# A change to a kernel

A Trainium2 kernel in raw Bass. Each change is traced through the code before it is run; then its result is given, and at the end why.

## The inputs

The reference program's inputs, by name, type and shape:

~~~text
x: float32 [16, 128, 128]
ctx_1024: float32 [16, 128, 128]
L0_xattn_w_q: float32 [128, 128]
L0_xattn_b_q: float32 [128]
L0_xattn_w_k: float32 [128, 128]
L0_xattn_b_k: float32 [128]
L0_xattn_w_v: float32 [128, 128]
L0_xattn_b_v: float32 [128]
L0_xattn_w_out: float32 [128, 128]
L0_xattn_b_out: float32 [128]
L0_ffn_router_w: float32 [16, 128]
L0_ffn_router_b: float32 [16]
L0_ffn_expert_w: float32 [16, 128, 128]
L1_xattn_gamma_x: float32 [128]
L1_xattn_beta_x: float32 [128]
L1_xattn_gamma_l: float32 [128]
L1_xattn_beta_l: float32 [128]
L1_xattn_Wq: float32 [128, 512]
L1_xattn_Wkv: float32 [128, 1024]
L1_xattn_Wo: float32 [512, 128]
L1_ffn_Wqkv: float32 [6, 128, 3072]
L1_ffn_q_scale: float32 [6, 64]
L1_ffn_k_scale: float32 [6, 64]
L1_ffn_Wo: float32 [6, 1024, 128]
L1_ffn_ln_g: float32 [6, 128]
L1_ffn_ln_b: float32 [6, 128]
L1_ffn_W1: float32 [6, 128, 682]
L1_ffn_b1: float32 [6, 682]
L1_ffn_W2: float32 [6, 341, 128]
L1_ffn_b2: float32 [6, 128]
~~~

## The kernel

This version passes the check below. Parts that the changes do not touch are left out, as marked.

~~~python
from contextlib import ExitStack
import concourse.bass as bass
from concourse import mybir
F32 = mybir.dt.float32
BF16 = mybir.dt.bfloat16
F32R = mybir.dt.float32r
ALU = mybir.AluOpType
ACT = mybir.ActivationFunctionType
AX = mybir.AxisListType
B, S, D = 16, 128, 128
HALF = D // 2
UNITS = 4 * B
UNROLL = 8
LN_EPS = 1e-5
CREDIT = 1
A_HEADS, A_DIM = 16, 8
EXPERTS, TOP_K, MOE_EPS = 16, 6, 1e-10
C_HEADS, C_DIM = 8, 64
C_INNER = C_HEADS * C_DIM
# ... lines 20 to 25 stand in the diff
QK_SCALE = 8.0
MASKED = -1e30
K_IDENT, K_SHIFT, K_COS, K_SIN, K_COST, K_SINT, K_HEAD = 0, 128, 256, 384, 512, 640, 768
K_ALL = K_HEAD + A_HEADS
class Pipeline:
    def __init__(self, eng, stages, units, unroll, per_batch):
        self.eng, self.stages, self.units, self.unroll, self.per_batch = eng, stages, units, unroll, per_batch
        self.depth = max(skew for skew, _ in stages)
        assert self.depth <= unroll and units % unroll == 0 and unroll % per_batch == 0
    def slot(self, first_unit, first_batch, c):
        for skew, fn in self.stages:
            k = c - skew
            if isinstance(first_unit, int) and not 0 <= first_unit + k < self.units:
                continue
            fn(first_unit + k, first_batch + k // self.per_batch, k % self.unroll)
    def start(self, *slots):
        for c in slots:
            self.slot(0, 0, c)
    def steady(self):
        with self.eng.Fori(1, self.units // self.unroll) as i:
            for c in range(self.unroll):
                self.slot(i * self.unroll, i * (self.unroll // self.per_batch), c)
    def finish(self, *slots):
        for c in slots:
            self.slot(self.units, self.units // self.per_batch, c)
# ... lines 51 to 55 left out
def build(nc, t, out):
    with ExitStack() as ctx:
        def sb(name, shape, dt=F32):
            return ctx.enter_context(nc.sbuf_tensor(name, shape, dt))
        def sem(name):
            return ctx.enter_context(nc.semaphore(name))
        def upto(before, n):
            return before + (max(n, 0) if isinstance(n, int) else n) + CREDIT
        bank = ctx.enter_context(nc.psum_tensor("bank", [128, 8, 512], F32))
        X = sb("X", [128, B, D])
        Y = sb("Y", [128, B, D])
        early = sb("early", [128, 2 * B * D])
        CTX = early[:, 0:B * D].rearrange("p (b n) -> p b n", n=D)
        ew = early[:, B * D:].rearrange("p (e n) -> p e n", n=D)
        l_raw = early[:, 0:3 * L_INNER]
        const = sb("const", [128, K_ALL])
        ident = const[:, K_IDENT:K_IDENT + 128]
        shift_t = const[:, K_SHIFT:K_SHIFT + 128]
        cos_t = const[:, K_COST:K_COST + 128]
        sin_t = const[:, K_SINT:K_SINT + 128]
        head_of = const[:, K_HEAD:K_HEAD + A_HEADS]
# ... lines 77 to 82 stand in the diff
        peak = sb("peak", [128, 2, 4])
        rsum = sb("rsum", [128, 2, 4])
        o = sb("o", [128, 2, 256])
        ln_st = sb("ln_st", [128, 4, 6])
        ln_mv = sb("ln_mv", [128, 4, 2])
        ln_rs = sb("ln_rs", [128, 4])
        n1 = sb("n1", [128, 2, D])
        n2 = sb("n2", [128, 2, D])
        nx = sb("nx", [128, 2, D])
# ... lines 92 to 95 left out
        l_qkT = sb("l_qkT", [128, 2, 512])
        l_oT = sb("l_oT", [128, 2, 8, 128])
        wa_raw = l_sq[:].rearrange("p (k n) -> p k n", n=D)
        waT = sb("waT", [128, 4, D])
        a_bq = sb("a_bq", [128, 1])
        a_bk = sb("a_bk", [128, 1])
# ... lines 102 to 113 stand in the diff
        rb = sb("rb", [128, EXPERTS])
        m_st = sb("m_st", [128, B, 6])
        m_mv = sb("m_mv", [128, B, 2])
        m_rs = sb("m_rs", [128, B])
# ... lines 118 to 128 left out
        m_acc = sb("m_acc", [128, 2, D])
# ... lines 130 to 133 left out
        c_wo = l_qkT[:, 0].rearrange("p (c n) -> p c n", n=D)
        c_x = sb("c_x", [128, 2, D])
        c_g = sb("c_g", [128, 4])
        c_kvT = l_qkT[:, 1].rearrange("p (a b n) -> p a b n", a=2, b=2)
# ... lines 138 to 142 left out
        l_wo = sb("l_wo", [128, L_INNER // 128, D])
        l_sc = sb("l_sc", [128, LAYERS, 2, L_DIM])
        l_tab = sb("l_tab", [128, LAYERS, 2, 2, L_DIM])
        xin = sb("xin", [128, 2, D])
        xsT = sb("xsT", [128, 2, 128])
        l_rot = sb("l_rot", [128, 2, 2, 512])
# ... lines 149 to 155 stand in the diff
        f_b1 = sb("f_b1", [128, 2, len(CHUNKS)])
        f_b2 = sb("f_b2", [128, D])
        f_st = sb("f_st", [128, 4, 6])
        f_mv = sb("f_mv", [128, 4, 2])
        f_rs = sb("f_rs", [128, 4])
        f_n = sb("f_n", [128, 4, D])
        f_nT = sb("f_nT", [128, 2, 512])
        f_ge = sb("f_ge", [128, 2, 512])
        f_h = sb("f_h", [128, 2, len(CHUNKS), 512])
        m_n = f_nT[:].rearrange("p g (a n) -> p g a n", a=4)
        m_mix = f_h[:, :, 0:2].rearrange("p j k (e n) -> p j (k e) n", n=D)
# ... lines 167 to 172 stand in the diff
        summed, stored = sem("summed"), sem("stored")
        stage_all = []
        def stage_sems(prefix, names):
            made = {n: sem(prefix + n) for n in names.split()}
            stage_all.extend(made.values())
            return made
        core = "s_done peaked sub_done exp_done turned probT_done pv_done rsum_done o_done "
        a = stage_sems("a_", core + "stats ln_stat pool_ln ln_rstd n_done x_turned xT_done proj qk_done v_done "
                 "km_done o_turned oT_done out_done biased res_done")
        m = stage_sems("m_", "stats ln_stat pool_ln ln_rstd n_done turned xT_done logits shifted exp_done g_chain "
                 "gate_done g_copied x_copied low_done high_done scaled mixed sum_chain summed res_done")
        c = stage_sems("c_", core + "stats ln_stat pool_ln ln_rstd n1_done stats2 ln_stat2 pool_ln2 ln_rstd2 n_done "
                 "x_turned kvT_done v_proj v_done qk_proj rot_done evac_done rope_done o_turned oT_done out_done "
                 "res_done y_copied y_stats y_stat y_pool y_rstd y_done")
        l = stage_sems("l_", core + "w_high_done w_split xin_done "
                 "x_turned xs_done x_high_done x_split qk_proj v_proj rot_done sq_done ss_done floored rn_done "
                 "add_done qk_done qk_turned qkT_done v_done o_turned oT_done out_done res_done")
        f = stage_sems("f_", "xs stats stat pool_st rstd n_done turned nT_done hidden gelu_done h_done out_mm yb_done "
                 "y_done")
        block = ctx.enter_context(nc.Block())
        def apart(eng):
            eng.sem_inc(passed[eng.engine], 1)
# ... lines 195 to 197 left out
        def _(sp):
            sp.dma_start(const[:], t["const"]).then_inc(ld_const, 16)
            sp.dma_start(X[:], t["x"].rearrange("b s d -> s b d")).then_inc(ld_x, 16)
            for k, n in enumerate(("w_q", "w_k", "w_v", "w_out")):
                sp.dma_start(wa_raw[:, k, :], t["L0_xattn_" + n]).then_inc(ld_a, 16)
            sp.dma_start(CTX, t["ctx_1024"].rearrange("b s d -> s b d")).then_inc(ld_ctx, 16)
            for dst, n in ((a_bq, "b_q"), (a_bk, "b_k")):
                sp.dma_start(dst[:], t["L0_xattn_" + n].rearrange("(p a) -> p a", a=1)).then_inc(ld_a, 16)
            for dst, n in ((a_bv, "b_v"), (a_bo, "b_out")):
                sp.dma_start(dst[:], t["L0_xattn_" + n].partition_broadcast(128)).then_inc(ld_a, 16)
            sp.dma_start(rw_raw[:], t["L0_ffn_router_w"]).then_inc(ld_m, 16)
            sp.dma_start(rb[:], t["L0_ffn_router_b"].partition_broadcast(128)).then_inc(ld_m, 16)
            sp.dma_start(ew, t["L0_ffn_expert_w"].rearrange("e h d -> h e d")).then_inc(ld_m, 16)
            sp.dma_start(cbf[:], t["const_bf"]).then_inc(ld_c, 16)
            sp.dma_start(c_wq, t["L1_xattn_Wq"]).then_inc(ld_c, 16)
            sp.dma_start(c_wkv, t["L1_xattn_Wkv"]).then_inc(ld_c, 16)
            heads = "p (h s n) -> p h s n"
            for s in range(2):
                sp.dma_start(c_wks.rearrange(heads, s=2, n=C_DIM // 2)[:, :, s],
# ... lines 217 to 250 stand in the diff
            sp.wait_ge(stored, 64)
        FW_DMAS = 5 + 2 * len(CHUNKS) + 1
        @block.gpsimd
        def _(pool):
# ... lines 255 to 261 stand in the diff
            def rstd(dst, var, chain, n, done):
                apart(pool)
                pool.tensor_scalar(dst, var, LN_EPS, None, ALU.add).then_inc(chain, 1)
                pool.wait_ge(chain, upto(0, n + 1))
                pool.tensor_tensor(dst, dst, minus_half[:, 0:dst.shape[1]], ALU.pow).then_inc(done, 1)
# ... lines 267 to 270 left out
            def a_mask_k(u, b, j):
# ... lines 272 to 274 left out
                pool.tensor_tensor(a_km[:, j % 2], a_k[:, j // 4, None, :].broadcast_to([128, 4, 128]),
                                   head_of[:, 4 * g:4 * g + 4, None].broadcast_to([128, 4, 128]),
                                   ALU.mult).then_inc(a["km_done"], 1)
# ... lines 278 to 285 left out
            def m_sum(u, b, j):
# ... lines 287 to 295 left out
                pool.tensor_tensor(m_acc[:, j], mix[:, 0:D], mix[:, D:2 * D], ALU.add).then_inc(m["summed"], 1)
# ... lines 297 to 328 left out
            def attention(ly):
                ub = ly * UNITS
                def l_norm(u, b, j):
# ... lines 332 to 340 left out
                    pool.tensor_tensor(v, v, l_rn[:, k, :, None].broadcast_to([128, 8, L_DIM]),
                                       ALU.mult).then_inc(l["qk_done"], 1)
# ... lines 343 to 362 left out
            first = attention(0)
# ... lines 364 to 371 left out
        def _(pe):
            def turn(s, base, u, j):
                pe.wait_ge(s["exp_done"], upto(base, u + 1))
                pe.wait_ge(s["probT_done"], upto(base, u))
                for h in range(4):
                    ins = pe.transpose(bank[:, 5, h * 128:(h + 1) * 128], prob[:, j % 2, h * 128:(h + 1) * 128],
                                       ident)
                ins.then_inc(s["turned"], 1)
# ... lines 380 to 461 left out
            def c_turn_x(u, b, j):
                if j % 4 == 0:
# ... lines 464 to 467 left out
                    pe.transpose(bank[:, 2, 128:256], n2[:, k], ident).then_inc(c["x_turned"], 1)
            def c_values(u, b, j):
                tile = j % 4
                if tile < 2:
                    pe.wait_ge(c["kvT_done"], upto(0, b + 1))
                    pe.wait_ge(c["v_done"], upto(0, b * 2 + tile))
# ... lines 474 to 485 left out
            def c_scores(u, b, j):
                pe.wait_ge(c["evac_done"], upto(0, u + 1))
                pe.wait_ge(c["rope_done"], upto(0, u + 1))
                pe.wait_ge(c["sub_done"], upto(0, u))
# ... lines 490 to 493 left out
            def c_pv(u, b, j):
                pe.wait_ge(c["probT_done"], upto(0, u + 1))
                pe.wait_ge(c["v_done"], upto(0, b * 2 + 2))
                pe.wait_ge(c["o_done"], upto(0, u))
# ... lines 498 to 503 left out
                ins.then_inc(c["pv_done"], 1)
            def c_turn_o(u, b, j):
                pe.wait_ge(c["o_done"], upto(0, u + 1))
                pe.wait_ge(c["oT_done"], upto(0, u))
                pe.wait_ge(c["res_done"], upto(0, b))
                pe.transpose(bank[:, 7, 0:128], o[:, j % 2, 0:128], ident).then_inc(c["o_turned"], 1)
            def c_output(u, b, j):
                if j % 4 == 3:
# ... lines 512 to 514 left out
                    ins.then_inc(c["out_done"], 1)
# ... lines 516 to 519 left out
            def attention(ly):
                ub, bb = ly * UNITS, ly * B
                def l_turn_x(u, b, j):
                    if j % 4 == 0:
# ... lines 524 to 527 left out
                        pe.transpose(bank[:, 7, 384:512], xin[:, j // 4], ident).then_inc(l["x_turned"], 1)
                def l_project(u, b, j):
# ... lines 530 to 538 left out
                    pe.wait_ge(l["v_done"], upto(ub, u))
# ... lines 540 to 543 left out
                def l_turn_qk(u, b, j):
                    pe.wait_ge(l["qk_done"], upto(ub, u + 1))
                    pe.wait_ge(l["qkT_done"], upto(ub, u))
                    for n in range(4):
# ... lines 548 to 576 stand in the diff
                    pe.wait_ge(l["o_done"], upto(ub, u + 1))
                    pe.wait_ge(l["oT_done"], upto(ub, u))
                    pe.wait_ge(l["res_done"], upto(bb, b))
                    turned = b + (r + 6) // 4 + 1
                    if isinstance(turned, int):
                        turned = min(turned, B)
                    pe.wait_ge(l["xs_done"], upto(bb * 2, turned * 2))
                    for p in range(2):
                        ins = pe.transpose(bank[:, 7, p * 128:(p + 1) * 128], o[:, j % 2, p * 128:(p + 1) * 128],
                                           ident)
                    ins.then_inc(l["o_turned"], 1)
                def l_output(u, b, j):
                    if j % 4 == 3:
                        pe.wait_ge(l["oT_done"], upto(ub, u + 1))
                        turned = b + 3
                        if isinstance(turned, int):
                            turned = min(turned, B)
                        pe.wait_ge(l["xs_done"], upto(bb * 2, turned * 2))
                        for p in range(8):
# ... lines 596 to 604 stand in the diff
                    v = bank[:, 1, :].rearrange("p (a n) -> p a n", a=4)
                    yg = Y[:, 4 * g:4 * g + 4, :]
                    pe.wait_ge(l["res_done"], upto(0, ly * B + 4 * g + 4))
                    if g == 0:
                        pe.wait_ge(l["v_done"], upto(ub, UNITS))
                    else:
                        pe.wait_ge(f["n_done"], upto(0, fb + g))
                    pe.matmul(v[:, :, 0:HALF], ident, yg[:, :, 0:HALF], start=True, stop=True)
                    pe.matmul(v[:, :, HALF:], shift_t, yg[:, :, HALF:], start=True, stop=True).then_inc(f["xs"], 1)
                def f_turn(g):
                    pe.wait_ge(f["n_done"], upto(0, fb + g + 1))
                    if g == 0:
                        pe.wait_ge(l["qkT_done"], upto(ub, UNITS))
# ... lines 618 to 620 left out
                    ins.then_inc(f["turned"], 1)
                def f_hidden(g, k):
                    c0, n = CHUNKS[k]
# ... lines 624 to 626 left out
                    if i == 0:
                        pe.wait_ge(l["sub_done"], upto(ub, UNITS))
                    if i == 1:
                        pe.wait_ge(l["probT_done"], upto(ub, UNITS))
                        pe.wait_ge(l["o_done"], upto(ub, UNITS))
                    at = 3 + i % 2 * 2
# ... lines 633 to 635 left out
                def f_out(g):
# ... lines 637 to 639 left out
                    pe.wait_ge(f["y_done"], upto(0, fb + g))
# ... lines 641 to 648 left out
            def rest_of_layer(ly, att, nxt):
# ... lines 650 to 654 left out
                pe.wait_ge(ld_fw, (ly + 1) * (16 * FW_DMAS))
# ... lines 656 to 661 left out
                for g in range(4):
                    if g > 0:
                        hidden(g, 0)
                    if g == 3 and nxt is not None:
                        pe.wait_ge(l["w_split"], upto(0, (ly + 2) * W_CHUNKS))
                        pe.wait_ge(ld_lw, (ly + 2) * 16)
# ... lines 668 to 675 left out
                    if g == 2 and nxt is not None:
                        pe.wait_ge(f["y_done"], upto(0, ly * 4 + 2))
# ... lines 678 to 680 left out
                        shift(g + 2)
                if nxt is not None:
                    nxt.start(3)
                output(3)
# ... lines 685 to 690 stand in the diff
            pe.wait_ge(c["res_done"], upto(0, B - 1))
            first.start(0)
            pe.wait_ge(l["w_split"], upto(0, W_CHUNKS))
            pe.wait_ge(c["evac_done"], upto(0, UNITS))
            pe.wait_ge(c["v_done"], upto(0, 2 * B))
            first.start(1)
            pe.wait_ge(l["xs_done"], upto(0, 2))
            second.finish(4)
            first.start(2)
            second.finish(5, 6)
            pe.wait_ge(c["oT_done"], upto(0, UNITS))
            pe.wait_ge(c["res_done"], upto(0, B))
            pe.wait_ge(ld_lw, 16)
            first.start(*range(3, UNROLL))
            with pe.Fori(0, LAYERS - 1) as ly:
# ... lines 706 to 708 left out
        def _(act):
            def exp(s, base, u, j, scale):
                act.wait_ge(s["sub_done"], upto(base, u + 1))
                act.wait_ge(s["turned"], upto(base, u - 1))
                act.activation(prob[:, j % 2, :], sm[:, j % 2, :], ACT.Exp, scale=scale).then_inc(s["exp_done"], 1)
            def copy_prob(s, base, u, j):
                act.wait_ge(s["turned"], upto(base, u + 1))
                act.wait_ge(s["pv_done"], upto(base, u - 1))
                act.activation(probT[:, j % 2, :], bank[:, 5, :], ACT.Copy).then_inc(s["probT_done"], 1)
# ... lines 718 to 721 left out
            act.activation(rwT[:], bank[:, 1, 0:EXPERTS], ACT.Copy).then_inc(w_copied, 1)
# ... lines 723 to 737 left out
            def a_copy_o(u, b, j):
                if j % 4 == 3:
                    act.wait_ge(a["o_turned"], upto(0, b + 1))
                    act.wait_ge(a["out_done"], upto(0, b))
                    act.activation(a_oT[:, j // 4], bank[:, 7, 0:128], ACT.Copy).then_inc(a["oT_done"], 1)
# ... lines 743 to 745 left out
            for g in range(4):
                act.wait_ge(m["turned"], upto(0, g + 1))
# ... lines 748 to 750 left out
            def m_copy_x(u, b, j):
                act.wait_ge(m["high_done"], upto(0, b - 1))
                act.activation(m_x[:, j], one(m_xT, b), ACT.Copy).then_inc(m["x_copied"], 1)
            def m_scale(u, b, j):
# ... lines 755 to 757 left out
                for e in range(EXPERTS // 2):
                    y = bank[:, 4 * j + e // 4, e % 4 * D:(e % 4 + 1) * D]
                    if e == 0:
                        ins = act.activation(m_mix[:, j, e], y, ACT.Identity, bias=m_g[:, j, EXPERTS:],
                                             scale=m_g[:, j, e:e + 1])
# ... lines 763 to 765 left out
            def m_exp(u, b, j):
                if isinstance(b, int) and b == 0:
                    act.wait_ge(m["shifted"], upto(0, 1))
                    act.activation(m_e[:].rearrange("p b e -> p (b e)"), m_lg[:].rearrange("p b e -> p (b e)"), ACT.Exp)\
                       .then_inc(m["exp_done"], 1)
            drive(act, [(0, m_copy_x), (0, m_exp), (1, m_scale)], B, 2, 1)
            act.wait_ge(ld_c, 16 * 10)
            def c_copy_x(u, b, j):
                if j % 4 == 0:
# ... lines 775 to 778 left out
                    for tile in range(2):
                        ins = act.activation(c_kvT[:, k, tile], bank[:, 2, tile * 128:(tile + 1) * 128], ACT.Identity,
                                             bias=c_g[:, 2 * tile + 1:2 * tile + 2],
                                             scale=c_g[:, 2 * tile:2 * tile + 1])
                    ins.then_inc(c["kvT_done"], 1)
            def c_copy_v(u, b, j):
                tile = j % 4
                if tile < 2:
                    act.wait_ge(c["v_proj"], upto(0, b * 2 + tile + 1))
                    act.wait_ge(c["pv_done"], upto(0, u - tile - 4))
                    act.activation(c_v[:, j // 4, tile, :, 0:C_DIM],
                                   bank[:, 1, :].rearrange("p (h n) -> p h n", n=C_DIM), ACT.Copy)\
                       .then_inc(c["v_done"], 1)
            def c_copy_qk(u, b, j):
# ... lines 793 to 796 left out
                act.activation(c_k[:, j % 2, 128:256], bank[:, 0, 256:384], ACT.Copy).then_inc(c["evac_done"], 1)
            def c_copy_o(u, b, j):
                act.wait_ge(c["o_turned"], upto(0, u + 1))
                act.wait_ge(c["out_done"], upto(0, b))
                act.activation(c_oT[:, j // 4, j % 4], bank[:, 7, 0:128], ACT.Copy).then_inc(c["oT_done"], 1)
            second = Pipeline(act, [(3, c_copy_x), (4, c_copy_qk), (4, c_copy_v),
                                    (6, lambda u, b, j: copy_prob(c, 0, u, j)), (7, c_copy_o),
                                    (5, lambda u, b, j: exp(c, 0, u, j, 1.0))], UNITS, UNROLL, 4)
            second.start(*range(UNROLL))
            second.steady()
            def attention(ly):
                ub, bb = ly * UNITS, ly * B
                def l_copy_x(u, b, j):
                    if j % 4 == 0:
                        k = j // 4
                        act.wait_ge(l["x_turned"], upto(bb, b + 1))
                        act.wait_ge(l["x_split"], upto(bb, b - 1))
                        act.activation(xsT[0:HALF, k], bank[0:HALF, 7, 384:512], ACT.Copy).then_inc(l["xs_done"], 1)
                        act.activation(xsT[HALF:, k, 1:], bank[HALF:, 7, 384:511], ACT.Copy).then_inc(l["xs_done"], 1)
# ... lines 816 to 826 stand in the diff
                    act.wait_ge(l["ss_done"], upto(ub, u))
                    act.activation(l_sq[:], bank[:, 0, :], ACT.Square).then_inc(l["sq_done"], 1)
                def l_copy_qk(u, b, j):
                    act.wait_ge(l["qk_turned"], upto(ub, u + 1))
                    act.wait_ge(l["s_done"], upto(ub, u - 1))
                    act.activation(l_qkT[:, j % 2], bank[:, 2, :], ACT.Copy).then_inc(l["qkT_done"], 1)
                def l_copy_o(u, b, j):
                    g = j % 4
                    act.wait_ge(l["o_turned"], upto(ub, u + 1))
# ... lines 836 to 844 stand in the diff
                    act.wait_ge(f["turned"], upto(0, fb + g + 1))
                    act.wait_ge(f["hidden"], upto(ly * 12, 3 * (g - 1)))
                    act.activation(f_nT[:, g % 2], bank[:, 2, :], ACT.Identity, bias=f_g[:, 1:2],
                                   scale=f_g[:, 0:1]).then_inc(f["nT_done"], 1)
                def f_gelu(g, k):
# ... lines 850 to 853 left out
                    act.activation(f_ge[0:n, i % 2], bank[0:n, 3 + i % 2 * 2, :], ACT.Gelu,
                                   bias=f_b1[0:n, 1, k:k + 1]).then_inc(f["gelu_done"], 1)
                return f_copy_n, f_gelu
            def rest_of_layer(ly, att, nxt):
# ... lines 858 to 860 left out
                act.wait_ge(ld_fw, (ly + 1) * (16 * FW_DMAS))
# ... lines 862 to 865 left out
                for g in range(4):
# ... lines 867 to 876 left out
                    if g < 3 and nxt is not None:
                        act.wait_ge(ld_raw, (ly + 2) * 16)
                        act.wait_ge(l["v_proj"], upto(0, (ly + 1) * UNITS))
# ... lines 880 to 885 left out
            def high_weights(ly, piece):
                at = slice(512 * piece, 512 * piece + 512)
                act.activation(w_high[:, at], l_raw[:, at], ACT.Copy).then_inc(l["w_high_done"], 1)
            first = attention(0)
            second.finish(0)
            act.wait_ge(ld_raw, 16)
# ... lines 892 to 899 left out
            first.start(*range(3, UNROLL))
            with act.Fori(0, LAYERS - 1) as ly:
                rest_of_layer(ly, attention(ly), attention(ly + 1))
            rest_of_layer(LAYERS - 1, attention(LAYERS - 1), None)
        @block.vector
        def _(dve):
            def normalise(dst, src, k, done):
                dve.tensor_scalar(dst, src, ln_mv[:, k, 0:1], ln_rs[:, k:k + 1], ALU.subtract, ALU.mult)\
                   .then_inc(done, 1)
            def find_peaks(s, base, u, j, scores, blocks):
                dve.wait_ge(s["s_done"], upto(base, u + 1))
                dve.tensor_reduce(peak[:, j % 2, 0:blocks], scores, AX.X, ALU.max).then_inc(s["peaked"], 1)
            def subtract_peaks(s, base, u, j, scores):
                k, (_, p, q, w) = j % 2, scores.shape
# ... lines 914 to 920 stand in the diff
                subtract_peaks(s, base, u, j, scores)
            def invert_sums(s, base, u, j, heads, width):
                ov = bank[:, 6, 0:heads * (width + 1)].rearrange("p (h n) -> p h n", h=heads)
                dve.wait_ge(s["pv_done"], upto(base, u + 1))
                dve.reciprocal(rsum[:, j % 2, 0:heads], ov[:, :, width]).then_inc(s["rsum_done"], 1)
            def divide(s, base, u, j, heads, width, dst):
                ov = bank[:, 6, 0:heads * (width + 1)].rearrange("p (h n) -> p h n", h=heads)
                dve.wait_ge(s["rsum_done"], upto(base, u + 1))
                dve.tensor_tensor(dst, ov[:, :, 0:width], rsum[:, j % 2, 0:heads, None]
                                  .broadcast_to([128, heads, width]), ALU.mult).then_inc(s["o_done"], 1)
# ... lines 931 to 946 left out
            def a_values(u, b, j):
                if j % 4 == 0:
                    dve.wait_ge(a["proj"], upto(0, b + 1))
                    dve.wait_ge(a["pv_done"], upto(0, u - 4))
                    dve.tensor_tensor(a_v[:, j // 4, :, 0:A_DIM],
                                      bank[:, 1, 0:128].rearrange("p (h n) -> p h n", n=A_DIM),
                                      a_bv[:].rearrange("p (h n) -> p h n", n=A_DIM), ALU.add).then_inc(a["v_done"], 1)
# ... lines 954 to 965 left out
            def a_residual(u, b, j):
                if j % 4 == 3:
                    k = j // 4
                    dve.wait_ge(a["out_done"], upto(0, b + 1))
# ... lines 970 to 986 left out
            def m_norm(g):
                dve.wait_ge(m["ln_rstd"], upto(0, g + 1))
                dve.wait_ge(m["turned"], upto(0, g - 1))
# ... lines 990 to 1048 left out
            def m_mix_in(u, b, j):
# ... lines 1050 to 1052 left out
                half = EXPERTS // 2
# ... lines 1054 to 1088 left out
            def c_rotate(u, b, j):
# ... lines 1090 to 1092 left out
                dve.tensor_tensor(c_r[:, k, 1], bank[:, 0, 384:512], sin_t, ALU.mult).then_inc(c["rot_done"], 1)
# ... lines 1094 to 1102 left out
            def c_residual(u, b, j):
                if j % 4 == 3:
                    k = j // 4
                    dve.wait_ge(c["out_done"], upto(0, b + 1))
                    dve.tensor_tensor(one(X, b), one(X, b), bank[:, 7, 128:256], ALU.add).then_inc(c["res_done"], 1)
                    dve.wait_ge(c["res_done"], upto(0, b + 1))
                    dve.tensor_scalar(c_x[:, k], one(X, b), 1.0, None, ALU.mult).then_inc(c["y_copied"], 1)
# ... lines 1110 to 1122 left out
            def attention(ly):
# ... lines 1124 to 1126 left out
                def l_copy_in(u, b, j):
                    if j % 4 == 0:
                        dve.wait_ge(l["x_turned"], upto(bb, b - 1))
                        dve.tensor_scalar(xin[:, j // 4], one(Y, b), 1.0, None, ALU.mult).then_inc(l["xin_done"], 1)
                def l_split_x(u, b, j):
# ... lines 1132 to 1136 left out
                def l_rotate(u, b, j):
# ... lines 1138 to 1140 left out
                    shape = [128, 2, 4, L_DIM]
                    dve.tensor_tensor(l_rot[:, k, 0].rearrange("p (q h n) -> p q h n", q=2, h=4),
                                      bank[:, 0, :].rearrange("p (q h n) -> p q h n", q=2, h=4),
                                      table(0)[:, :, None, :].broadcast_to(shape), ALU.mult)
                    shape = [128, 2, 4, 2, L_DIM // 2]
                    dve.tensor_tensor(
                        l_rot[:, k, 1].rearrange("p (q h s n) -> p q h s n", q=2, h=4, s=2),
                        bank[:, 0, :].rearrange("p (q h s n) -> p q h s n", q=2, h=4, s=2)[:, :, :, ::-1, :],
                        table(1).rearrange("p q (s n) -> p q s n", s=2)[:, :, None].broadcast_to(shape),
                        ALU.mult).then_inc(l["rot_done"], 1)
                def l_sum_squares(u, b, j):
                    k = j % 2
                    dve.wait_ge(l["sq_done"], upto(ub, u + 1))
# ... lines 1154 to 1177 stand in the diff
                    dve.wait_ge(f["xs"], upto(0, fb + g + 1))
                    v = bank[:, 1, :].rearrange("p (a n) -> p a n", a=4)
                    apart(dve)
                    for q in range(4):
# ... lines 1182 to 1184 left out
                    apart(dve)
# ... lines 1186 to 1188 left out
                def f_norm(g):
                    v = bank[:, 1, :].rearrange("p (a n) -> p a n", a=4)
                    dve.wait_ge(f["rstd"], upto(0, fb + g + 1))
                    dve.wait_ge(f["turned"], upto(0, fb + g))
# ... lines 1193 to 1196 left out
                def f_gated(g, k):
# ... lines 1198 to 1201 left out
                    dve.scalar_tensor_tensor(f_h[0:n, g % 2, k], bank[0:n, 4 + i % 2 * 2, :], f_b1[0:n, 0, k:k + 1],
                                             f_ge[0:n, i % 2], ALU.add, ALU.mult).then_inc(f["h_done"], 1)
                def f_residual(g):
# ... lines 1205 to 1207 left out
                    dve.tensor_tensor(yg, yg, bank[:, 7, :], ALU.add).then_inc(f["y_done"], 1)
                return f_stats, f_norm, f_gated, f_residual
            def rest_of_layer(ly, att, nxt):
# ... lines 1211 to 1217 left out
                dve.wait_ge(ld_fw, (ly + 1) * (16 * FW_DMAS))
# ... lines 1219 to 1221 left out
                for g in range(4):
# ... lines 1223 to 1234 left out
                    if g == 2 and nxt is not None:
                        dve.wait_ge(f["y_done"], upto(0, ly * 4 + 1))
# ... lines 1237 to 1249 left out
                else:
                    dve.wait_ge(f["y_done"], upto(0, ly * 4 + 4))
                    nxt.start(4, 5, 6, 7)
            def add_up(g):
                s = slice(4 * g, 4 * g + 4)
                dve.wait_ge(f["y_done"], upto(0, (LAYERS - 1) * 4 + g + 1))
                dve.tensor_tensor(X[:, s, :], X[:, s, :], Y[:, s, :], ALU.add).then_inc(summed, 1)
            def low_weights(ly, piece):
                at = slice(512 * piece, 512 * piece + 512)
# ... lines 1259 to 1261 left out
            first = attention(0)
# ... lines 1263 to 1283 left out
def constants():
# ... lines 1285 to 1290 left out
    half = np.arange(0, L_DIM, 2, dtype=f)
# ... lines 1292 to 1296 left out
    scale = base[None, :] ** ((t - S // 2) / f(WINDOW // 2))[:, None]
    scale = np.concatenate([scale, scale], -1)
# ... lines 1299 to 1325 left out
~~~

## The check

Each version is built for the chip and then run in the instruction-level simulator with its race detector on. The run must end, and the outputs must be finite and agree with the reference within bounds. A version can fail by a data race, a semaphore race, a deadlock, NaN or inf, wrong values, a read of memory that it has not written, or a refusal by the build. The simulator fills memory that was never written with NaN and refuses most reads of bytes that still belong to an earlier tile.

## Change 1, to the kernel above

~~~diff
--- before.py
+++ after.py
@@ -20,6 +20,9 @@
 LAYERS, L_HEADS, L_DIM, WINDOW = 6, 16, 64, 32
 L_INNER = L_HEADS * L_DIM
 W_CHUNKS = 3 * L_INNER // 512
+BAND = 2 * WINDOW
+PV_AT = (256, 256)
+WINDOWS = S // WINDOW
 PIECES = ((0, 1), (2, 3, 4), (5,))
 FF = int(D * 4 * 2 / 3)
 CHUNKS = [(c, min(128, FF - c)) for c in range(0, FF, 128)]
@@ -77,6 +80,7 @@
         cbf = sb("cbf", [128, 384], BF16)
         ident_bf, mask_bf = cbf[:, 0:128], cbf[:, 128:384]
         minus_half = sb("minus_half", [128, 8])
+        l_mask = sb("l_mask", [128, 2 * BAND], BF16)
         sm = sb("sm", [128, 2, 512])
         prob = sb("prob", [128, 2, 512])
         probT = sb("probT", [128, 2, 512])
@@ -102,12 +106,13 @@
         a_bv = sb("a_bv", [128, D])
         a_bo = sb("a_bo", [128, D])
         xcT = sb("xcT", [128, 2, 2, 128])
-        a_q = sb("a_q", [128, 2, 128])
-        a_k = sb("a_k", [128, 2, 128])
-        a_km = sb("a_km", [128, 2, 4, 128])
+        stash = sb("stash", [128, 2 * 2 * 4 * 2 * (L_DIM + 1)])
+        a_km = stash[:, 0:1024].rearrange("p (k h n) -> p k h n", k=2, h=4)
+        l_v2, l_v3 = (stash[:, 1040 * k:1040 * (k + 1)].rearrange("p (b u r n) -> p b u r n", b=2, u=4, r=2)
+                      for k in range(2))
+        a_q, a_k, a_o, a_oT = (stash[:, 1040 + 256 * k:1296 + 256 * k].rearrange("p (k n) -> p k n", k=2)
+                               for k in range(4))
         a_v = sb("a_v", [128, 2, A_HEADS, A_DIM + 1])
-        a_o = sb("a_o", [128, 2, D])
-        a_oT = sb("a_oT", [128, 2, D])
         a_y = sb("a_y", [128, 2, D])
         rw_raw = sb("rw_raw", [EXPERTS, D])
         rwT = sb("rwT", [128, EXPERTS])
@@ -149,7 +154,7 @@
         l_ss = sb("l_ss", [128, 2, 8])
         l_rn = sb("l_rn", [128, 2, 8])
         l_qk = sb("l_qk", [128, 2, 512])
-        l_v = sb("l_v", [128, UNROLL, 4, L_DIM + 1])
+        l_v = sb("l_v", [128, 2, 2, 4, 2, L_DIM + 1])
         f_w1 = sb("f_w1", [128, 2 * FF])
         f_w2 = sb("f_w2", [128, len(CHUNKS), D])
         f_g = sb("f_g", [128, 2])
@@ -167,6 +172,7 @@
         ld_const, ld_x, ld_ctx, ld_a = (sem(n) for n in ("ld_const", "ld_x", "ld_ctx", "ld_a"))
         ld_m, ld_c, ld_sc, ld_raw, ld_lw, ld_fw = (sem(n) for n in ("ld_m", "ld_c", "ld_sc", "ld_raw", "ld_lw", "ld_fw"))
         preset = sem("preset")
+        ld_mask, moved = sem("ld_mask"), sem("moved")
         tables = sem("tables")
         passed = {nc.vector.engine: sem("passed_dve"), nc.gpsimd.engine: sem("passed_pool")}
         w_turned, w_copied = sem("w_turned"), sem("w_copied")
@@ -217,34 +223,66 @@
                              t["L1_xattn_Wkv"][:, 0:C_INNER].rearrange(heads, s=2, n=C_DIM // 2)[:, :, 1 - s])\
                   .then_inc(ld_c, 16)
             sp.dma_start(c_wo, t["L1_xattn_Wo"].rearrange("(c p) n -> p c n", p=128)).then_inc(ld_c, 16)
+            for w in range(WINDOWS):
+                first = max(w - 1, 0) * WINDOW
+                rows = slice(w * WINDOW, (w + 1) * WINDOW)
+                for p in range(2):
+                    sp.dma_start(l_mask[rows, p * BAND:(p + 1) * BAND],
+                                 t["const_bf"][rows, 128 + first:128 + first + BAND]).then_inc(ld_mask, 16)
             for k, n in enumerate(("gamma_x", "beta_x", "gamma_l", "beta_l")):
                 sp.dma_start(c_g[:, k:k + 1], t["L1_xattn_" + n].rearrange("(p a) -> p a", a=1)).then_inc(ld_c, 16)
             for k, n in enumerate(("q_scale", "k_scale")):
                 sp.dma_start(l_sc[:, :, k, :], t["L1_ffn_" + n].partition_broadcast(128)).then_inc(ld_sc, 16)
             sp.wait_ge(m["high_done"], upto(0, B))
             sp.wait_ge(c["n1_done"], upto(0, B))
-            with sp.Fori(0, LAYERS) as ly:
-                def layer(n):
-                    x = t["L1_ffn_" + n]
-                    v = x[bass.ds(ly, 1)]
-                    return v.rearrange("a b c -> (a b) c") if len(x.shape) == 3 else v.rearrange("a b -> (a b)")
-                sp.wait_ge(l["w_split"], upto(0, ly * W_CHUNKS))
-                sp.dma_start(l_raw, layer("Wqkv")).then_inc(ld_raw, 16)
-                sp.wait_ge(l["out_done"], upto(0, ly * B))
-                sp.dma_start(l_wo[:], layer("Wo").rearrange("(c p) n -> p c n", p=128)).then_inc(ld_lw, 16)
-                sp.wait_ge(f["y_done"], upto(0, ly * 4))
-                sp.dma_start(f_w1[:], layer("W1")).then_inc(ld_fw, 16)
+            def layer(name, ly):
+                x = t["L1_ffn_" + name]
+                v = x[bass.ds(ly, 1)]
+                return v.rearrange("a b c -> (a b) c") if len(x.shape) == 3 else v.rearrange("a b -> (a b)")
+            def load_projections(ly):
+                sp.dma_start(l_raw, layer("Wqkv", ly)).then_inc(ld_raw, 16)
+            def load_output(ly):
+                sp.dma_start(l_wo[:], layer("Wo", ly).rearrange("(c p) n -> p c n", p=128)).then_inc(ld_lw, 16)
+            def load_feed_forward(ly):
+                sp.dma_start(f_w1[:], layer("W1", ly)).then_inc(ld_fw, 16)
                 full = FF // 128 * 128
                 sp.dma_start(f_w2[:, 0:full // 128, :],
-                             layer("W2")[0:full].rearrange("(c p) n -> p c n", p=128)).then_inc(ld_fw, 16)
-                sp.dma_start(f_w2[0:FF - full, full // 128, :], layer("W2")[full:FF]).then_inc(ld_fw, 16)
-                sp.dma_start(f_g[:, 0:1], layer("ln_g").rearrange("(p a) -> p a", a=1)).then_inc(ld_fw, 16)
-                sp.dma_start(f_g[:, 1:2], layer("ln_b").rearrange("(p a) -> p a", a=1)).then_inc(ld_fw, 16)
+                             layer("W2", ly)[0:full].rearrange("(c p) n -> p c n", p=128)).then_inc(ld_fw, 16)
+                sp.dma_start(f_w2[0:FF - full, full // 128, :], layer("W2", ly)[full:FF]).then_inc(ld_fw, 16)
+                sp.dma_start(f_g[:, 0:1], layer("ln_g", ly).rearrange("(p a) -> p a", a=1)).then_inc(ld_fw, 16)
+                sp.dma_start(f_g[:, 1:2], layer("ln_b", ly).rearrange("(p a) -> p a", a=1)).then_inc(ld_fw, 16)
                 for s in range(2):
                     for k, (c0, n) in enumerate(CHUNKS):
-                        sp.dma_start(f_b1[0:n, s, k:k + 1], layer("b1")[s * FF + c0:s * FF + c0 + n]
+                        sp.dma_start(f_b1[0:n, s, k:k + 1], layer("b1", ly)[s * FF + c0:s * FF + c0 + n]
                                      .rearrange("(p a) -> p a", a=1)).then_inc(ld_fw, 16)
-                sp.dma_start(f_b2[:], layer("b2").partition_broadcast(128)).then_inc(ld_fw, 16)
+                sp.dma_start(f_b2[:], layer("b2", ly).partition_broadcast(128)).then_inc(ld_fw, 16)
+            def move_values(ub, b, k):
+                sp.wait_ge(l["v_done"], upto(ub, 4 * b + 4))
+                if not isinstance(b, int) or b >= 2:
+                    sp.wait_ge(l["pv_done"], upto(ub, 4 * b - 4))
+                for dst, half, at in ((l_v2, 0, 32), (l_v2, 1, 32), (l_v3, 0, 64), (l_v3, 1, 0)):
+                    sp.dma_start(dst[64 * half:64 * half + 64, k], l_v[at:at + 64, k, half]).then_inc(moved, 16)
+            def serve_layer(ly, last):
+                ub = ly * UNITS
+                if not last:
+                    sp.wait_ge(l["w_split"], upto(0, (ly + 1) * W_CHUNKS))
+                    load_projections(ly + 1)
+                for b in range(2):
+                    move_values(ub, b, b)
+                with sp.Fori(1, B // 2) as i:
+                    for k in range(2):
+                        move_values(ub, 2 * i + k, k)
+                if not last:
+                    sp.wait_ge(l["out_done"], upto(0, (ly + 1) * B))
+                    load_output(ly + 1)
+                    sp.wait_ge(f["y_done"], upto(0, (ly + 1) * 4))
+                    load_feed_forward(ly + 1)
+            load_projections(0)
+            load_output(0)
+            load_feed_forward(0)
+            with sp.Fori(0, LAYERS - 1) as ly:
+                serve_layer(ly, False)
+            serve_layer(LAYERS - 1, True)
             for g in range(4):
                 sp.wait_ge(summed, g + 1)
                 sp.dma_start(out[4 * g:4 * g + 4].rearrange("b s d -> s b d"), X[:, 4 * g:4 * g + 4]).then_inc(stored, 16)
@@ -255,7 +293,7 @@
             pool.memset(minus_half[:], -0.5)
             pool.memset(a_v[:, :, :, A_DIM:], 1.0)
             pool.memset(c_v[:, :, :, :, C_DIM:], 1.0)
-            pool.memset(l_v[:, :, :, L_DIM:], 1.0)
+            pool.memset(l_v[:, :, :, :, :, L_DIM:], 1.0)
             pool.memset(m_p[:, :, EXPERTS:], -1.0)
             pool.memset(xsT[:, :, 0:1], 0.0).then_inc(preset, 1)
             pool.wait_ge(preset, 1)
@@ -548,29 +586,49 @@
                         ins = pe.transpose(bank[:, 2, n * 128:(n + 1) * 128],
                                            l_qk[:, j % 2, n * 128:(n + 1) * 128], ident)
                     ins.then_inc(l["qk_turned"], 1)
+                def l_turn(u, b, j):
+                    pe.wait_ge(l["exp_done"], upto(ub, u + 1))
+                    pe.wait_ge(l["probT_done"], upto(ub, u))
+                    for r in range(2):
+                        ins = pe.transpose(bank[:, 5, r * 128:(r + 1) * 128], prob[:, j % 2, r * 128:(r + 1) * 128],
+                                           ident)
+                    ins.then_inc(l["turned"], 1)
                 def l_scores(u, b, j):
                     pe.wait_ge(l["qkT_done"], upto(ub, u + 1))
-                    pe.wait_ge(l["sub_done"], upto(ub, u))
+                    pe.wait_ge(l["sub_done"], upto(ub, u - 1))
+                    at = j % 2 * 2 * BAND
                     for r in range(2):
-                        pe.matmul(bank[:, 3 + r, 0:256], ident_bf, mask_bf, start=True, stop=False,
+                        pe.matmul(bank[:, 3 + r, at:at + 2 * BAND], ident_bf, l_mask[:], start=True, stop=False,
                                   skip_group_check=True)
                     for p in range(2):
-                        for r in range(2):
-                            rows = slice(64 * r, 64 * r + 64)
-                            ins = pe.matmul(bank[:, 3 + r, 128 * p:128 * p + 128],
-                                            l_qkT[rows, j % 2, 128 * p:128 * p + 128],
-                                            l_qkT[rows, j % 2, 256 + 128 * p:384 + 128 * p],
-                                            start=False, stop=True, skip_group_check=True)
+                        for w in range(WINDOWS):
+                            keys = 256 + 128 * p + max(w - 1, 0) * WINDOW
+                            queries = 128 * p + w * WINDOW
+                            for r in range(2):
+                                rows = slice(64 * r, 64 * r + 64)
+                                ins = pe.matmul(bank[w * WINDOW:(w + 1) * WINDOW, 3 + r,
+                                                     at + BAND * p:at + BAND * (p + 1)],
+                                                l_qkT[rows, j % 2, queries:queries + WINDOW],
+                                                l_qkT[rows, j % 2, keys:keys + BAND],
+                                                start=False, stop=True, skip_group_check=True)
                     ins.then_inc(l["s_done"], 1)
                 def l_pv(u, b, j):
                     pe.wait_ge(l["probT_done"], upto(ub, u + 1))
-                    pe.wait_ge(l["v_done"], upto(ub, u + 1))
                     pe.wait_ge(l["o_done"], upto(ub, u))
-                    w = L_DIM + 1
-                    for h in range(4):
-                        n = h % 2 * 2 + h // 2
-                        ins = pe.matmul(bank[:, 6, h * w:(h + 1) * w], probT[:, j % 2, n * 128:(n + 1) * 128],
-                                        l_v[:, j, h, :], start=True, stop=True)
+                    if j % 4 == 0:
+                        pe.wait_ge(moved, (ly * B + b + 1) * 64)
+                    k, g = j // 4, j % 4
+                    values = ((l_v[:, k, 0], l_v[:, k, 0], l_v2[:, k], l_v3[:, k]),
+                              (l_v3[:, k], l_v3[:, k], l_v2[:, k], l_v[:, k, 1]))
+                    for r in range(2):
+                        for w in range(WINDOWS):
+                            for p in range(2):
+                                rows = slice(64 * p, 64 * p + 64)
+                                at = PV_AT[p] + (L_DIM + 1) * r
+                                ins = pe.matmul(bank[w * WINDOW:(w + 1) * WINDOW, 6 - p, at:at + L_DIM + 1],
+                                                probT[rows, j % 2, 128 * r + w * WINDOW:128 * r + (w + 1) * WINDOW],
+                                                values[p][w][rows, g, r], start=True, stop=True,
+                                                skip_group_check=True)
                     ins.then_inc(l["pv_done"], 1)
                 def l_turn_o(u, b, j):
                     r = j % 4
@@ -596,9 +654,8 @@
                             ins = pe.matmul(bank[:, 7, 256:384], l_oT[:, j // 4, p], l_wo[:, p],
                                             start=p == 0, stop=p == 7)
                         ins.then_inc(l["out_done"], 1)
-                return Pipeline(pe, [(6, lambda u, b, j: turn(l, ub, u, j)), (4, l_scores), (7, l_turn_o), (6, l_pv),
-                                     (3, l_turn_qk), (7, l_output), (0, l_turn_x), (1, l_project)],
-                                UNITS, UNROLL, 4)
+                return Pipeline(pe, [(6, l_turn), (1, l_project), (4, l_scores), (6, l_pv), (3, l_turn_qk),
+                                     (7, l_turn_o), (7, l_output), (0, l_turn_x)], UNITS, UNROLL, 4)
             def feed_forward(ly, last):
                 fb, ub = ly * 4, ly * UNITS
                 def f_shift(g):
@@ -685,6 +742,7 @@
                 if nxt is not None:
                     pe.wait_ge(f["y_done"], upto(0, ly * 4 + 4))
                     nxt.start(4, 5, 6, 7)
+            pe.wait_ge(ld_mask, 16 * 2 * WINDOWS)
             first = attention(0)
             second.finish(0, 1, 2, 3)
             pe.wait_ge(c["oT_done"], upto(0, UNITS - 3))
@@ -816,11 +874,20 @@
                         act.wait_ge(l["xs_done"], upto(bb * 2, b * 2 + 2))
                         act.wait_ge(l["v_proj"], upto(ub, u - 4))
                         act.activation(xs_part[:, 0, k], xsT[:, k], ACT.Copy).then_inc(l["x_high_done"], 1)
+                def l_exp(u, b, j):
+                    act.wait_ge(l["sub_done"], upto(ub, u + 1))
+                    act.wait_ge(l["turned"], upto(ub, u - 1))
+                    act.activation(prob[:, j % 2, 0:4 * BAND], sm[:, j % 2, 0:4 * BAND], ACT.Exp, scale=QK_SCALE)\
+                       .then_inc(l["exp_done"], 1)
+                def l_copy_prob(u, b, j):
+                    act.wait_ge(l["turned"], upto(ub, u + 1))
+                    act.wait_ge(l["pv_done"], upto(ub, u - 1))
+                    act.activation(probT[:, j % 2, 0:256], bank[:, 5, 0:256], ACT.Copy).then_inc(l["probT_done"], 1)
                 def l_copy_v(u, b, j):
                     act.wait_ge(l["v_proj"], upto(ub, u + 1))
                     act.wait_ge(l["pv_done"], upto(ub, u - 7))
-                    act.activation(l_v[:, j, :, 0:L_DIM],
-                                   bank[:, 1, 0:256].rearrange("p (h n) -> p h n", n=L_DIM), ACT.Copy)\
+                    act.activation(l_v[:, j // 4, :, j % 4, :, 0:L_DIM],
+                                   bank[:, 1, 0:256].rearrange("p (h r n) -> p h r n", h=2, r=2), ACT.Copy)\
                        .then_inc(l["v_done"], 1)
                 def l_square(u, b, j):
                     act.wait_ge(l["qk_proj"], upto(ub, u + 1))
@@ -836,9 +903,8 @@
                     act.wait_ge(l["out_done"], upto(bb, b))
                     act.activation(l_oT[:, j // 4, 2 * g:2 * g + 2].rearrange("p a n -> p (a n)"),
                                    bank[:, 7, 0:256], ACT.Copy).then_inc(l["oT_done"], 1)
-                return Pipeline(act, [(6, lambda u, b, j: copy_prob(l, ub, u, j)), (1, l_copy_x),
-                                      (5, lambda u, b, j: exp(l, ub, u, j, QK_SCALE)), (7, l_copy_o), (3, l_copy_qk),
-                                      (1, l_square), (1, l_copy_v)], UNITS, UNROLL, 4)
+                return Pipeline(act, [(6, l_copy_prob), (1, l_copy_x), (5, l_exp), (1, l_square), (1, l_copy_v),
+                                      (3, l_copy_qk), (7, l_copy_o)], UNITS, UNROLL, 4)
             def feed_forward(ly):
                 fb = ly * 4
                 def f_copy_n(g):
@@ -914,7 +980,7 @@
                 dve.wait_ge(s["exp_done"], upto(base, u - 1))
                 dve.wait_ge(s["peaked"], upto(base, u + 1))
                 peaks = peak[:, k, 0:p * q].rearrange("p (a b) -> p a b", a=p)[:, :, :, None]
-                dve.tensor_tensor(sm[:, k].rearrange("p (a b n) -> p a b n", a=p, b=q), scores,
+                dve.tensor_tensor(sm[:, k, 0:p * q * w].rearrange("p (a b n) -> p a b n", a=p, b=q), scores,
                                   peaks.broadcast_to([128, p, q, w]), ALU.subtract).then_inc(s["sub_done"], 1)
             def shift_scores(s, base, u, j, scores, blocks):
                 find_peaks(s, base, u, j, scores, blocks)
@@ -1154,24 +1220,35 @@
                     dve.wait_ge(l["rn_done"], upto(ub, u - 1))
                     dve.tensor_reduce(l_ss[:, k], l_sq[:].rearrange("p (h n) -> p h n", n=L_DIM), AX.X, ALU.add)\
                        .then_inc(l["ss_done"], 1)
+                def scores(j):
+                    at = j % 2 * 2 * BAND
+                    return bank[:, 3:5, at:at + 2 * BAND].rearrange("p a (b n) -> p a b n", b=2)
                 def l_peaks(u, b, j):
-                    find_peaks(l, ub, u, j, bank[:, 3:5, 0:256].rearrange("p a (b n) -> p a b n", b=2), 4)
+                    find_peaks(l, ub, u, j, scores(j), 4)
                 def l_floor(u, b, j):
                     dve.wait_ge(l["ss_done"], upto(ub, u + 1))
                     apart(dve)
                     dve.tensor_scalar(l_ss[:, j % 2], l_ss[:, j % 2], 1e-24, None, ALU.max).then_inc(l["floored"], 1)
                 def l_shift(u, b, j):
-                    subtract_peaks(l, ub, u, j, bank[:, 3:5, 0:256].rearrange("p a (b n) -> p a b n", b=2))
+                    subtract_peaks(l, ub, u, j, scores(j))
                 def l_divide(u, b, j):
+                    ov = bank[:, 5:7, 256:256 + 2 * (L_DIM + 1)].rearrange("p a (r n) -> p a r n", r=2)
+                    sums = rsum[:, j % 2, 0:4].rearrange("p (a r) -> p a r", a=2)
                     dve.wait_ge(l["o_turned"], upto(ub, u - 1))
-                    invert_sums(l, ub, u, j, 4, L_DIM)
-                    divide(l, ub, u, j, 4, L_DIM, o[:, j % 2].rearrange("p (h n) -> p h n", n=L_DIM))
+                    dve.wait_ge(l["pv_done"], upto(ub, u + 1))
+                    dve.reciprocal(sums, ov[:, :, :, L_DIM]).then_inc(l["rsum_done"], 1)
+                    dve.wait_ge(l["rsum_done"], upto(ub, u + 1))
+                    dve.tensor_tensor(o[:, j % 2].rearrange("p (a r n) -> p a r n", a=2, r=2)[:, ::-1],
+                                      ov[:, :, :, 0:L_DIM],
+                                      sums[:, :, :, None].broadcast_to([128, 2, 2, L_DIM]), ALU.mult)\
+                       .then_inc(l["o_done"], 1)
                 def l_residual(u, b, j):
                     if j % 4 == 3:
                         dve.wait_ge(l["out_done"], upto(bb, b + 1))
                         dve.tensor_tensor(one(Y, b), one(Y, b), bank[:, 7, 256:384], ALU.add).then_inc(l["res_done"], 1)
-                return Pipeline(dve, [(0, l_copy_in), (1, l_split_x), (4, l_peaks), (2, l_floor), (4, l_shift), (6, l_divide),
-                                      (7, l_residual), (1, l_rotate), (1, l_sum_squares)], UNITS, UNROLL, 4)
+                return Pipeline(dve, [(0, l_copy_in), (1, l_split_x), (2, l_floor), (1, l_rotate), (4, l_peaks),
+                                      (4, l_shift), (1, l_sum_squares), (6, l_divide), (7, l_residual)],
+                                UNITS, UNROLL, 4)
             def feed_forward(ly):
                 fb = ly * 4
                 def f_stats(g):
~~~

### Trace

1. The hunks in order.
   - Constants: `BAND`=64, `PV_AT`=(256,256), `WINDOWS`=4.
   - `l_mask` [128,128] bf16 is new. `stash` (2080 fp32) now holds `a_km`, `a_q`, `a_k`, `a_o`, `a_oT`, and later `l_v2`/`l_v3`.
   - `l_v` becomes [128,2,2,4,2,65]. Semaphores `ld_mask` and `moved` are new.
   - SP gets eight mask loads, loads split into functions, and `move_values` copying `l_v` into `l_v2`/`l_v3`. Pool's memset of ones follows the new shape.
   - PE gets `l_turn` (bank 5, columns 0:256), banded `l_scores` (banks 3 and 4, two column slots), `l_pv` (banks 6 and 5, columns 256:386) and a new stage order.
   - ACT gets `l_exp`, `l_copy_prob`, the new `l_copy_v` and a new order.
   - DVE gets narrower `sm` writes, `scores(j)`, a new `l_divide` over banks 5:7 and a new order.

2. Mask. Each of 4 windows issues 2 DMAs of 16, so 128; PE waits `16 * 2 * WINDOWS` = 128. First key per window is 0, 0, 32, 64, and `128 + first` picks those columns. Written before read, all 128 rows covered.

3. Scores arithmetic. `ident_bf` by `l_mask` with start=True writes 128 columns at `at`, setting the bits there in all four quadrants. The 32-row products with start=False then add: K=64 at row 64r, output at partition 32w, columns `at + 64p`. Row tile r always goes to bank 3+r, so two row tiles do not share a bank here. `sm` gets r*128 + p*64 + key, 2*2*64 = 256 columns, and `l_exp` reads 0:256. Consistent.

4. Values. After `l_turn`, row 64p+key and column 128r+query hold head (p,r). For p=0, windows 0 and 1 use `l_v` rows 0:64, window 2 uses `l_v2` (from rows 32:96), window 3 uses `l_v3` (from 64:128). For p=1, windows 0 and 1 use `l_v3[64:128]` from rows 0:64, window 2 uses `l_v2`, window 3 uses `l_v` rows 64:128. Keys match. In `l_divide`, bank 5 is p=1 and bank 6 is p=0, and `[:, ::-1]` on `o` swaps them back. The numbers are right.

5. Stash. `l_v2` covers 0:1040, `l_v3` 1040:2080; `a_oT` ends at 2064, within 2080. Does a move overwrite live a-stage data? The move waits `l["v_done"]`, which ACT raises after `v_proj`, which PE raises after all its a-stage matmuls. PE is the last reader of that data but for `a_k`, which Pool reads to make the `a_km` that PE then reads. The chain covers it.

6. `moved`. Two batches sharing one semaphore could let early increments of b+1 stand in for b; the Trainium skill's DMA page warns of exactly this. Batch b+1 is issued after `v_done` of unit 4b+7, projected by PE in slot 4b+8. PE passes `wait_ge(moved, (ly * B + b + 1) * 64)` in slot 4b+6, earlier in its program. So b is fully counted before b+1 starts. The destination slot is guarded by `pv_done` 4b-4; for b=0,1 of a later layer `l_copy_v` waits `pv_done` at `upto(ub, u-7)`, which is the whole previous layer. Closed.

7. Deadlock. In slot c, PE's `l_turn(c-6)` needs ACT's exp from slot c-1; `l_pv(c-6)` needs the divide of slot c-1 and a move fed by slot 4b+4; DVE's peaks need PE scores of the same slot. SP reaches `move_values` of layer ly+1 after `y_done` of layer ly, and PE's `nxt.start(4, 5, 6, 7)` also comes after that. No cycle in the printed waits.

8. Bank 5. Before, bank 5 held only transposed probabilities and bank 6 only the products. Now PV for p=1 writes bank 5, and DVE reads it in `l_divide`. What keeps the next `l_turn` off that bank while DVE reads? For unit u, `l_pv(u)` runs in PE slot u+6 and raises `pv_done`; DVE then reads `bank[:, 5:7, 256:386]` twice and raises `o_done`. In slot u+7 PE begins with `l_turn(u+1)`, whose waits are `exp_done` for u+1 and `probT_done` for u.

9. Can either wait imply divide(u)? exp(u+1) needs `sub_done` of u+1, done by DVE in slot u+5; divide(u) is in slot u+6. The copy of u needs only `turned` of u and `pv_done` of u-2. Between them in PE slot u+6, `l_turn_o(u-1)` waits `o_done` for u-1 only, and `l_turn_qk(u+3)` needs a floor done in DVE slot u+5. The first printed PE wait covering divide(u) is `pe.wait_ge(l["o_done"], upto(ub, u))` in `l_pv(u+1)`, after the transpose. Example: u=1, transpose of unit 2 into bank 5 in slot 8 against the divide of unit 1 in DVE slot 7. Nothing printed orders them.

10. Is disjoint columns enough? No: the Trainium skill's PSUM page says a TensorE write and a VectorE read in one bank and quadrant collide even at disjoint columns, and must be guarded by bank and quadrant. The surrounding code respects this: `l_turn_o` waits `xs_done` and `res_done` though it writes 0:256 of bank 7 while those readers use 256:512. ACT's `l_copy_prob(u+1)` likewise reads bank 5 with no wait on `o_done`, so ACT and DVE can meet there too.

11. Banks 3 and 4 repeat the pattern. `l_scores` now waits `sub_done` at `upto(ub, u - 1)`, so unit u-1 may still be read by `l_peaks`/`l_shift` (DVE slot u+3) while PE writes unit u in slot u+4. `qkT_done` for u traces back to a floor in DVE slot u+2, which orders nothing. Some waits of `l_project` are left out; `l_split_x` could order one unit in four, yet the bank 5 case does not depend on them.

12. Weighing. Layout, counts and DMA ordering hold. The shared banks 3, 4 and 5 are left unordered between PE and DVE, with the scores pair reached first in the pipeline and the bank 5 pair next. The forecast is a PSUM bank conflict reported as a data race; the remaining doubt is whether the detector works on banks or on bytes.

Verdict before the run: it fails with a data race (chance of passing: 27 in 100).

### Result

The version failed with a data race.

~~~text
PsumBankConflict: PSUM bank conflict (core 0): PE WRITE(bank) and the earlier DVE READ(bank) both use PSUM bank 3, partitions 0-31, and nothing orders them: the earlier instruction is DVE instruction #1328 and engine PE is only synchronized with DVE instructions through #1327.
Prior Instruction I-7716 : DVE TensorReduce wait:S[l_s_done]>=3 out=[dt.float32@peak_set+4:[[8, 128], [1, 4]]] in=[dt.float32@bank_set+1664:[[4096, 128], [512, 2], [64, 2], [1, 64]]] op=AluOpType.max axis=AxisListType.X  update:S[l_peaked]++1
Current Instruction I-2194 :  PE Matmult wait:S[l_sub_done]>=2 out=[dt.float32@bank_set+1536:[[4096, 128], [1, 128]]] in=[dt.bfloat16@l_mask_set:[[128, 128], [1, 128]], dt.bfloat16@cbf_set:[[384, 128], [1, 128]]] start_tensor_calc=True stop_tensor_calc=False tile_size=(128, 128) tile_position=(0, 0) 
~~~

## Trying a fix

Step 11 found it. PE's mask matmul of unit 2 (`l_sub_done`>=2, columns from 1536) meets DVE's reduce of unit 1 (`l_s_done`>=3, from 1664) in bank 3. `l_scores` must wait for unit 1's subtraction. Steps 8 to 10 show bank 5 needs `o_done` in `l_turn`.

~~~diff
--- before.py
+++ after.py
@@ -588,4 +588,5 @@
                     ins.then_inc(l["qk_turned"], 1)
                 def l_turn(u, b, j):
+                    pe.wait_ge(l["o_done"], upto(ub, u))
                     pe.wait_ge(l["exp_done"], upto(ub, u + 1))
                     pe.wait_ge(l["probT_done"], upto(ub, u))
@@ -596,5 +597,5 @@
                 def l_scores(u, b, j):
                     pe.wait_ge(l["qkT_done"], upto(ub, u + 1))
-                    pe.wait_ge(l["sub_done"], upto(ub, u - 1))
+                    pe.wait_ge(l["sub_done"], upto(ub, u))
                     at = j % 2 * 2 * BAND
                     for r in range(2):
~~~

Both waits name DVE work of the preceding slot, so they should add no cycle. They order every DVE read of banks 3, 4 and 5 before PE's next write; `turned` carries that order to ACT's copy from bank 5. The counts keep `CREDIT`, so unit 0 of layer 0 passes. The remaining risk is a second fault in the moved values, the reused `stash` or a left-out wait that leaned on the old stage order. Chance of passing: 77 in 100.

The patched version passed the check.

The run confirms that both waits together satisfy the check without deadlock; neither edit was tested alone, and the patched version was not run on a chip. It cures the fault. PE no longer overlaps one unit's scores with DVE's reads of the previous unit, so the alternating `at` slots remain without use. The forecast's "every DVE read" is too wide: `f_gated` reads bank 4, which these waits do not order.

## Why change 1 failed

The deciding rule is in the PSUM page of the Trainium skill: guard by bank and quadrant, not by address.

Before the change, `l_scores` waited `upto(ub, u)`. The subtraction of a unit waits on that unit's `peaked`, so its `sub_done` covers both DVE reads. Bank 5 needed no such wait, because the attention products went to bank 6.

A chip would be harmed whenever the accesses overlap in time: that page measured the TensorE-write with VectorE-read pair as an error, at disjoint columns too, and colliding reads mostly return wrong data.

The trace in hindsight. The forecast before the first run was right. Step 11 names the reported pair, and step 10 supplies the bank rule; step 12 puts the scores pair first.

Step 8 is false in "Before, bank 5 held only transposed probabilities and bank 6 only the products": `f_hidden` has `at = 3 + i % 2 * 2`, banks 3 and 5, and `f_gated` reads `4 + i % 2 * 2`, banks 4 and 6. The finding does not depend on it.

Step 5's "PE is the last reader" and step 11's `l_split_x` remark rest on left-out lines.

The result settles step 12's doubt: the detector goes by bank. The second fault, bank 5 between `l_turn` and `l_divide`, was never run as a failure. The patched version closes it with `pe.wait_ge(l["o_done"], upto(ub, u))` in `l_turn`, which makes the same wait in `l_pv` redundant.

To carry over. When a change places a second result in a PSUM bank that another engine accesses, or relaxes a wait on such a bank, check that any two engines' accesses to the same bank and quadrant are still ordered, since disjoint columns do not separate them.
